# A change to a kernel

A Trainium2 kernel in raw Bass. Each change is traced through the code before it is run; then its result is given, and at the end why.

## The inputs

From the reference program:

~~~python
kernel_name = 'mk_dlrm_tower_d1_rec_r8_03b613'
~~~

The reference program's inputs, by name, type and shape:

~~~text
r_dense_proj: float32 [2048, 128]
ids: int32 [2048, 26]
tbl_0: float32 [12500, 128]
tbl_1: float32 [12500, 128]
tbl_2: float32 [125000, 128]
tbl_3: float32 [1000, 128]
tbl_4: float32 [12500, 128]
tbl_5: float32 [12500, 128]
tbl_6: float32 [12500, 128]
tbl_7: float32 [1250, 128]
tbl_8: float32 [12500, 128]
tbl_9: float32 [1250, 128]
tbl_10: float32 [1250, 128]
tbl_11: float32 [12500, 128]
tbl_12: float32 [1000, 128]
tbl_13: float32 [1000, 128]
tbl_14: float32 [1000, 128]
tbl_15: float32 [1250, 128]
tbl_16: float32 [1000, 128]
tbl_17: float32 [1000, 128]
tbl_18: float32 [1000, 128]
tbl_19: float32 [1000, 128]
tbl_20: float32 [1000, 128]
tbl_21: float32 [1250, 128]
tbl_22: float32 [1250, 128]
tbl_23: float32 [1250, 128]
tbl_24: float32 [12500, 128]
tbl_25: float32 [1250, 128]
W_top1: float32 [607, 512]
b_top1: float32 [512]
W_top2: float32 [512, 256]
b_top2: float32 [256]
W_top3: float32 [256, 1]
~~~

## The kernel

This version passes the check below.

~~~python
import concourse.bass as bass
from concourse import mybir
from contextlib import ExitStack
P = 128
TABLE_ROWS = [12500, 12500, 125000, 1000, 12500, 12500, 12500, 1250, 12500, 1250, 1250, 12500, 1000,
              1000, 1000, 1250, 1000, 1000, 1000, 1000, 1000, 1250, 1250, 1250, 12500, 1250]
BATCH, D, H1, H2 = 2048, 128, 512, 256
FEATURES = len(TABLE_ROWS)
VECS = FEATURES + 1
TILES = BATCH // P
PAIRS = TILES // 2
COLS = 2 * P
HC1, HC2 = H1 // P, H2 // P
STEPS = [([4, 13, 14], 8), ([15, 17, 18], 8), ([19, 20, 21], 8), ([26], 10)]
SEL_P = 125
NSEL = sum(len(fs) for fs, _ in STEPS)
STEP_AT = [sum(len(fs) for fs, _ in STEPS[:q]) for q in range(len(STEPS))]
WIDEST = max(len(fs) for fs, _ in STEPS)
SPREAD_PITCH = COLS + 4
SPREAD_SLOTS = 2
HOT_SLOTS = 3
PAIR_CHUNKS = sum(n for _, n in STEPS)
CHUNK_AT = [sum(n for _, n in STEPS[:q]) for q in range(len(STEPS))]
GROUPS = [[1, 2, 3, 5], [6, 7, 8, 9], [10, 11, 12, 16], [22, 23, 24, 25]]
NGROUPS = len(GROUPS)
NGATHER = sum(len(g) for g in GROUPS)
SLOT_OF_GROUP = [sum(len(g) for g in GROUPS[:k]) for k in range(NGROUPS)]
ORDER = [0] + [f for fs, _ in STEPS for f in fs] + [f for g in GROUPS for f in g]
assert sorted(ORDER) == list(range(VECS))
SEL_POS, GATHER_POS = 1, 1 + NSEL
N_PER = VECS - 1
RECTANGLES = [[(0, 8, 11, 27)],
              [(8, 17, 17, 27), (0, 4, 4, 11), (0, 3, 1, 4)],
              [(17, 22, 22, 27), (8, 12, 12, 17), (4, 8, 8, 11), (4, 7, 5, 8), (8, 11, 9, 12),
               (12, 16, 13, 17), (17, 21, 18, 22), (22, 26, 23, 27)]]
PLACED = []
CHUNK_SIZES = []
for _k, _rectangles in enumerate(RECTANGLES):
    _row = 0
    for _n0, _n1, _m0, _m1 in _rectangles:
        PLACED.append((_k, _row, (_n0, _n1, _m0, _m1)))
        _row += (_n1 - _n0) * (_m1 - _m0)
    CHUNK_SIZES.append(_row)
NPAIRCHUNKS = len(CHUNK_SIZES)
LAST_BY_SP, LAST_BY_ACT, LAST_BY_POOL = (0, 1, 4, 5), (2, 3, 8, 11), (6, 7, 9, 10)
PACK = 16 * len(PLACED)
GRAM_ROWS = 16
PIECES, PIECE_ROWS = 8, 4
VEC_SLOTS = 4
UNIT_USES = HC1 + HC2 + 1
LAST_USES = (PAIRS - 1) * UNIT_USES
DENSE_SLOTS = 3
def pair_row(n, m):
    return D + n * N_PER - n * (n - 1) // 2 + (m - n - 1)
def weight_rows():
    for k, row, (n0, n1, m0, m1) in PLACED:
        for n in range(n0, n1):
            for m in range(max(m0, n + 1), m1):
                a, b = sorted((ORDER[n], ORDER[m]))
                yield k, row + (n - n0) * (m1 - m0) + (m - m0), pair_row(a, b)
def weave(chunks, others):
    out = [step for at, steps in others if at < 0 for step in steps]
    for n, chunk in enumerate(chunks):
        out.append(chunk)
        out += [step for at, steps in others if at == n for step in steps]
    return out
def chunks_of(i, q):
    return [("select", i, q, c) for c in range(STEPS[q][1])]
def evictions(i, q):
    return [("evict", i, q, 0), ("evict", i, q, 1)]
def products_of(t, at):
    return [(at + 3 + 4 * h, [("products", t, p) for p in range(4 * h, 4 * h + 4)] + [("copy", t, h)]) for h in (0, 1)]
def plan():
    out = [("table", k) for k in range(3)] + [("lead",)]
    out += weave(chunks_of(0, 0), [(1, [("table", 3)]), (4, [("table", 4)]), (7, [("table", 5)])]) + evictions(0, 0)
    out += weave(chunks_of(0, 1), [(1, [("table", 6)]), (4, [("table", 7)]), (7, [("table", 8)])]) + evictions(0, 1)
    for i in range(PAIRS):
        a, b, last = 2 * i, 2 * i + 1, i == PAIRS - 1
        others = products_of(b - 2, 0) if i else [(2, [("table", 9)]), (17, [("w1",)])]
        others += [(3, [("group", a, 0)]), (7, evictions(i, 2) + [("group", a, 1)]), (12, [("group", a, 2)]),
                   (16, [("group", a, 3)])]
        if i >= 2:
            others += [(1, [("hidden1", i - 2, 2)]), (5, [("hidden1", i - 2, 3)]), (9, [("hidden2", i - 2, 0)]),
                       (11, [("hidden2", i - 2, 1)]), (14, [("out", i - 2)])]
        out += weave(chunks_of(i, 2) + chunks_of(i, 3), others) + evictions(i, 3)
        if last:
            break
        others = products_of(a, 1)
        others += [(3, [("group", b, 0)]), (6, [("group", b, 1)]), (7, evictions(i + 1, 0)), (10, [("group", b, 2)]),
                   (14, [("group", b, 3)])]
        if i >= 1:
            others += [(2, [("split", i - 1)]), (8, [("hidden1", i - 1, 0)]), (12, [("hidden1", i - 1, 1)])]
        out += weave(chunks_of(i + 1, 0) + chunks_of(i + 1, 1), others) + evictions(i + 1, 1)
    out += [("group", b, 0), ("split", PAIRS - 2)]
    out += [step for _, steps in products_of(a, 0) for step in steps]
    out += [("hidden1", PAIRS - 2, 0), ("group", b, 1)]
    out += [("hidden1", PAIRS - 2, c) for c in (1, 2, 3)]
    out += [("hidden2", PAIRS - 2, 0), ("group", b, 2), ("hidden2", PAIRS - 2, 1), ("out", PAIRS - 2)]
    out += [("group", b, 3), ("dense", PAIRS - 1)]
    out += [step for _, steps in products_of(b, 0) for step in steps] + [("split", PAIRS - 1)]
    out += [("hidden1", PAIRS - 1, c) for c in range(HC1)] + [("hidden2", PAIRS - 1, c) for c in range(HC2)]
    return out + [("out", PAIRS - 1)]
PLAN = plan()
EVICTS = [step[1:] for step in PLAN if step[0] == "evict"]
def evicted(i, q, s):
    return EVICTS.index((i, q, s)) + 1
def chunks_before(i, q):
    return i * PAIR_CHUNKS + CHUNK_AT[q]
def use_of(unit, k):
    return unit * UNIT_USES + k
def dlrm_tower(nc, dense_t, ids_gather, ids_select, tables, w1_pairs, w1_dense_rows, w1_tail_rows, w2, small_cols, out):
    f32, f32r, i32 = mybir.dt.float32, mybir.dt.float32r, mybir.dt.int32
    ALU = mybir.AluOpType
    ACT = mybir.ActivationFunctionType
    ctx = ExitStack()
    with ctx:
        def sb(name, shape, dt=f32):
            return ctx.enter_context(nc.sbuf_tensor(name, shape, dt))
        def bank(name):
            return ctx.enter_context(nc.psum_tensor(name, [P, 512], f32))
        def sem(name):
            return ctx.enter_context(nc.semaphore(name))
        ident = sb("ident", [P, P])
        row8_i, row10_i = sb("row8_i", [P, 8], i32), sb("row10_i", [P, 10], i32)
        row8, row10 = sb("row8", [P, 8]), sb("row10", [P, 10])
        ids_all = sb("ids_all", [P, TILES, FEATURES], i32)
        spread = sb("spread", [P, SPREAD_SLOTS, WIDEST, SPREAD_PITCH], i32)
        onehot = sb("onehot", [P, HOT_SLOTS, WIDEST * COLS], f32r)
        hi8, lo8 = sb("hi8", [P, 9, 8 * D], f32r), sb("lo8", [P, 9, 8 * D], f32r)
        hi10, lo10 = sb("hi10", [P, 10 * D], f32r), sb("lo10", [P, 10 * D], f32r)
        gathered = sb("gathered", [P, 2, NGATHER, D])
        dense = sb("dense", [P, DENSE_SLOTS, COLS])
        vecs = sb("vecs", [P, VEC_SLOTS, P, VECS])
        products_all = sb("products", [P, N_PER, P])
        products = products_all[0:N_PER, :, :]
        packed = sb("packed", [P, NPAIRCHUNKS, COLS])
        packed_hi = sb("packed_hi", [P, NPAIRCHUNKS, COLS], f32r)
        packed_lo = sb("packed_lo", [P, NPAIRCHUNKS, COLS], f32r)
        w1_hi = sb("w1_hi", [P, NPAIRCHUNKS, H1], f32r)
        w1_lo = sb("w1_lo", [P, NPAIRCHUNKS, H1], f32r)
        w1_dense = sb("w1_dense", [P, H1])
        w2_sb = sb("w2_sb", [P, HC1, H2])
        small = sb("small", [P, HC1 + 2 * HC2])
        hidden = sb("hidden", [P, HC1 + HC2, COLS])
        hidden1, hidden2 = hidden[:, 0:HC1, :], hidden[:, HC1:HC1 + HC2, :]
        y = sb("y", [P, TILES])
        raw8_a = vecs[:, 2:4, :, :].rearrange("p s b n -> p (s b n)")[:, 0:6 * 8 * D].rearrange("p (k d) -> p k d", k=6)
        raw8_b = products_all[:, :, :].rearrange("p m b -> p (m b)")[:, 0:3 * 8 * D].rearrange("p (k d) -> p k d", k=3)
        raw10 = hidden[:, :, :].rearrange("p c b -> p (c b)")[:, 0:10 * D]
        w1_raw = products_all[:, :, :].rearrange("p m b -> p (m b)")[:, 0:NPAIRCHUNKS * H1] \
            .rearrange("p (k n) -> p k n", n=H1)
        w1_tail = packed[:, 0:H1 // COLS, :].rearrange("p c b -> p (c b)")
        bank_s = [bank(f"bank_s{k}") for k in range(4)]
        bank_m = bank("bank_m")
        bank_t = bank("bank_t")
        bank_g = [bank(f"bank_g{k}") for k in range(2)]
        s_ident0, s_ident, s_iota, s_rows = sem("s_ident0"), sem("s_ident"), sem("s_iota"), sem("s_rows")
        s_ids, s_small, s_w1d, s_w1p, s_w2 = sem("s_ids"), sem("s_small"), sem("s_w1d"), sem("s_w1p"), sem("s_w2")
        s_raw = [sem(f"s_raw{k}") for k in range(NSEL)]
        s_hi, s_lo = sem("s_hi"), sem("s_lo")
        s_w1_hi, s_w1_lo, s_w1sum = sem("s_w1_hi"), sem("s_w1_lo"), sem("s_w1sum")
        s_spread = [sem(f"s_spread{k}") for k in range(SPREAD_SLOTS)]
        s_dense = [sem(f"s_dense{k}") for k in range(DENSE_SLOTS)]
        s_gath = [[sem(f"s_gath{s}_{g}") for g in range(NGROUPS)] for s in range(2)]
        s_onehot, s_sel, s_ev = sem("s_onehot"), sem("s_sel"), sem("s_ev")
        s_t, s_t_act = sem("s_t"), sem("s_t_act")
        s_g, s_g_act, s_g_dve = sem("s_g"), sem("s_g_act"), sem("s_g_dve")
        s_pack, s_pack_act, s_pack_pool = sem("s_pack"), sem("s_pack_act"), sem("s_pack_pool")
        s_packed_hi, s_packed_lo = sem("s_packed_hi"), sem("s_packed_lo")
        s_mlp, s_m_act = sem("s_mlp"), sem("s_m_act")
        s_out = sem("s_out")
        block = ctx.enter_context(nc.Block())
        def table_of(k):
            if k < 9:
                return hi8[:, k, :], lo8[:, k, :], (raw8_a[:, k, :] if k < 6 else raw8_b[:, k - 6, :]), 8
            return hi10[:, :], lo10[:, :], raw10, 10
        def selected_bank(q, j):
            return bank_s[2 * (q % 2) + j // 2], (j % 2) * COLS
        def mlp_bank(use):
            return bank_m if use < LAST_USES else bank_s[(use - LAST_USES) % 4]
        def load_table(engine, k):
            f = [f for fs, _ in STEPS for f in fs][k]
            _, _, raw, chunks = table_of(k)
            src = tables[f - 1].rearrange("(p c) d -> p (c d)", c=chunks)
            lead = SEL_P // 16 * 16
            engine.dma_start(raw[0:lead, :], src[0:lead, :]).then_inc(s_raw[k], 16)
            engine.dma_start(raw[lead:SEL_P, :], src[lead:SEL_P, :]).then_inc(s_raw[k], 16)
        def pack_part(engine, t, n):
            k, row, (n0, n1, m0, m1) = PLACED[n]
            s = t % 2
            return engine.dma_start(packed[row:row + (n1 - n0) * (m1 - m0), k, s * P:(s + 1) * P],
                                    products[n0:n1, m0 - 1:m1 - 1, :])
        @block.sync
        def _(sp):
            def load_spread(u):
                i, q = divmod(u, len(STEPS))
                n = len(STEPS[q][0])
                if u >= SPREAD_SLOTS:
                    pi, pq = divmod(u - SPREAD_SLOTS, len(STEPS))
                    sp.wait_ge(s_onehot, chunks_before(pi, pq) + STEPS[pq][1])
                sp.dma_start(spread[:, u % SPREAD_SLOTS, 0:n, 0:COLS],
                             ids_select[i:i + 1, STEP_AT[q]:STEP_AT[q] + n, :].to_broadcast([P, n, COLS])) \
                    .then_inc(s_spread[u % SPREAD_SLOTS], 16)
            def load_dense(i):
                if i >= DENSE_SLOTS:
                    sp.wait_ge(s_mlp, use_of(i - DENSE_SLOTS, HC1 - 1) + 1)
                sp.dma_start(dense[:, i % DENSE_SLOTS, :], dense_t[:, i * COLS:(i + 1) * COLS]) \
                    .then_inc(s_dense[i % DENSE_SLOTS], 16)
            def pack(t):
                sp.wait_ge(s_g_act, 2 * t + 2)
                sp.wait_ge(s_g_dve, 2 * t + 2)
                if t >= 2 and t % 2 == 0:
                    sp.wait_ge(s_packed_lo, t // 2)
                for n in range(len(PLACED)):
                    if t < TILES - 1 or n in LAST_BY_SP:
                        pack_part(sp, t, n).then_inc(s_pack, 16)
            sp.dma_start(ids_all[:, :, :], ids_gather).then_inc(s_ids, 16)
            for q in range(3):
                if q < 2:
                    load_spread(q)
                for k in range(3 * q, 3 * q + 3):
                    load_table(sp, k)
            load_spread(2)
            load_table(sp, 9)
            load_dense(0)
            sp.dma_start(w1_dense[:, :], w1_dense_rows).then_inc(s_w1d, 16)
            sp.dma_start(w1_tail, w1_tail_rows).then_inc(s_w1d, 16)
            sp.dma_start(w2_sb[:, :, :], w2).then_inc(s_w2, 16)
            sp.dma_start(small[:, :], small_cols).then_inc(s_small, 16)
            load_dense(1)
            sp.wait_ge(s_lo, 9)
            sp.dma_start(w1_raw, w1_pairs).then_inc(s_w1p, 16)
            for i in range(PAIRS):
                load_spread(4 * i + 3)
                if i + 1 < PAIRS:
                    load_spread(4 * i + 4)
                if i > 0:
                    pack(2 * i - 1)
                if i + 1 < PAIRS:
                    load_spread(4 * i + 5)
                    load_spread(4 * i + 6)
                if i + 2 < PAIRS:
                    load_dense(i + 2)
                pack(2 * i)
            pack(TILES - 1)
            sp.wait_ge(s_m_act, use_of(PAIRS - 1, UNIT_USES - 1) + 1)
            sp.dma_start(out.rearrange("(p t) o -> p (t o)", t=TILES), y[:, :]).then_inc(s_out, 16)
            sp.wait_ge(s_out, 16)
        @block.gpsimd
        def _(pool):
            pool.memset(ident[:, :], 0.0).then_inc(s_ident0, 1)
            pool.iota(row8_i[:, :], pattern=[[1, 8]], base=0, channel_multiplier=8).then_inc(s_iota, 1)
            pool.iota(row10_i[:, :], pattern=[[1, 10]], base=0, channel_multiplier=10).then_inc(s_iota, 1)
            pool.wait_ge(s_ident0, 1)
            pool.affine_select(out=ident[:, :], in_=ident[:, :], compare_op=ALU.not_equal, fill=1.0,
                               base=0, pattern=[[-1, P]], channel_multiplier=1).then_inc(s_ident, 1)
            pool.wait_ge(s_ids, 16)
            for t in range(TILES):
                for g, features in enumerate(GROUPS):
                    if t >= 2:
                        pool.wait_ge(s_t, (t - 2) * NGROUPS + g + 1)
                    for j, f in enumerate(features):
                        pool.indirect_dma_start(
                            out=gathered[:, t % 2, SLOT_OF_GROUP[g] + j, :], out_offset=None, in_=tables[f - 1][:, :],
                            in_offset=bass.IndirectOffsetOnAxis(ap=ids_all[:, t, f - 1:f], axis=0)) \
                            .then_inc(s_gath[t % 2][g], 16)
            pool.wait_ge(s_g_act, 2 * TILES)
            pool.wait_ge(s_g_dve, 2 * TILES)
            for n in LAST_BY_POOL:
                pack_part(pool, TILES - 1, n).then_inc(s_pack_pool, 16)
        @block.tensor
        def _(pe):
            def select(i, q, c):
                features, chunks = STEPS[q]
                if c == 0:
                    if i > 0 or q >= 2:
                        before = (i, q - 2) if q >= 2 else (i - 1, q + 2)
                        pe.wait_ge(s_ev, evicted(*before, 1))
                    if i == 0:
                        pe.wait_ge(s_hi, STEP_AT[q] + len(features))
                        pe.wait_ge(s_lo, STEP_AT[q] + len(features))
                number = chunks_before(i, q) + c
                pe.wait_ge(s_onehot, number + 1)
                for j in range(len(features)):
                    hi, lo, _, _ = table_of(STEP_AT[q] + j)
                    dst, at = selected_bank(q, j)
                    for part in (hi, lo):
                        last = nc.tensor.matmul(dst[:, at:at + COLS], part[0:SEL_P, c * D:(c + 1) * D],
                                                onehot[0:SEL_P, number % HOT_SLOTS, j * COLS:(j + 1) * COLS],
                                                start=part is hi and c == 0 and at == 0,
                                                stop=part is lo and c == chunks - 1, skip_group_check=True)
                last.then_inc(s_sel, 1)
            def group(t, g):
                u = t * NGROUPS + g
                if u == 0:
                    pe.wait_ge(s_ident, 1)
                if u >= 1:
                    pe.wait_ge(s_t_act, u)
                n = len(GROUPS[g])
                pe.wait_ge(s_gath[t % 2][g], 16 * n * (t // 2 + 1))
                for j in range(n):
                    last = nc.tensor.transpose(bank_t[:, j * P:(j + 1) * P],
                                               gathered[:, t % 2, SLOT_OF_GROUP[g] + j, :], ident[:, :])
                last.then_inc(s_t, 1)
            def multiply(t, piece):
                i, s = divmod(t, 2)
                h, rows = piece // 4, range(piece % 4 * PIECE_ROWS, (piece % 4 + 1) * PIECE_ROWS)
                if piece == 0:
                    pe.wait_ge(s_t_act, (t + 1) * NGROUPS)
                    pe.wait_ge(s_ev, evicted(i, 3, s))
                if piece % 4 == 0 and t >= 1:
                    pe.wait_ge(s_g_act, 2 * t + h - 1)
                    pe.wait_ge(s_g_dve, 2 * t + h - 1)
                for r in rows:
                    for j in range(4):
                        b = h * 64 + j * GRAM_ROWS + r
                        last = nc.tensor.matmul(bank_g[h][32 * j:32 * j + N_PER, r * N_PER:(r + 1) * N_PER],
                                                vecs[:, t % VEC_SLOTS, b, 0:N_PER], vecs[:, t % VEC_SLOTS, b, 1:VECS],
                                                start=True, stop=True)
                if piece % 4 == 3:
                    last.then_inc(s_g, 1)
            def dense_part(unit, c):
                nc.tensor.matmul(mlp_bank(use_of(unit, c))[:, 0:COLS], w1_dense[:, c * P:(c + 1) * P],
                                 dense[:, unit % DENSE_SLOTS, :], start=True, stop=False)
            def last_dense(unit):
                pe.wait_ge(s_ev, len(EVICTS))
                for c in range(HC1):
                    dense_part(unit, c)
            def hidden1_part(unit, c):
                use = use_of(unit, c)
                dst = mlp_bank(use)[:, 0:COLS]
                if c == 0:
                    if unit == 0:
                        pe.wait_ge(s_w1sum, 1)
                        pe.wait_ge(s_w1_lo, 1)
                    pe.wait_ge(s_packed_lo, unit + 1)
                if 0 < use < LAST_USES:
                    pe.wait_ge(s_m_act, use)
                if use < LAST_USES:
                    dense_part(unit, c)
                for k, rows in enumerate(CHUNK_SIZES):
                    for n, (w, x) in enumerate(((w1_hi, packed_hi), (w1_lo, packed_hi), (w1_hi, packed_lo))):
                        last = nc.tensor.matmul(dst, w[0:rows, k, c * P:(c + 1) * P], x[0:rows, k, :],
                                                start=False, stop=k == NPAIRCHUNKS - 1 and n == 2)
                last.then_inc(s_mlp, 1)
            def hidden2_part(unit, c):
                use = use_of(unit, HC1 + c)
                if unit == 0 and c == 0:
                    pe.wait_ge(s_w2, 16)
                if c > 0:
                    pe.wait_ge(s_m_act, use if use < LAST_USES else use - 3)
                for k in range(HC1):
                    if c == 0:
                        pe.wait_ge(s_m_act, use if use < LAST_USES else use_of(unit, k) + 1)
                    last = nc.tensor.matmul(mlp_bank(use)[:, 0:COLS], w2_sb[:, k, c * P:(c + 1) * P],
                                            hidden1[:, k, :], start=k == 0, stop=k == HC1 - 1)
                last.then_inc(s_mlp, 1)
            def out_part(unit):
                use = use_of(unit, UNIT_USES - 1)
                if unit == 0:
                    pe.wait_ge(s_small, 16)
                pe.wait_ge(s_m_act, use)
                for s in range(COLS // P):
                    for k in range(HC2):
                        last = nc.tensor.matmul(mlp_bank(use)[:, s:s + 1], hidden2[:, k, s * P:(s + 1) * P],
                                                small[:, HC1 + HC2 + k:HC1 + HC2 + k + 1], start=k == 0, stop=k == HC2 - 1)
                last.then_inc(s_mlp, 1)
            for step in PLAN:
                if step[0] == "select":
                    select(*step[1:])
                elif step[0] == "group":
                    group(*step[1:])
                elif step[0] == "products":
                    multiply(*step[1:])
                elif step[0] == "dense":
                    last_dense(*step[1:])
                elif step[0] == "hidden1":
                    hidden1_part(*step[1:])
                elif step[0] == "hidden2":
                    hidden2_part(*step[1:])
                elif step[0] == "out":
                    out_part(*step[1:])
        @block.scalar
        def _(act):
            def store(dst, src):
                return nc.scalar.activation(dst, src, ACT.Copy)
            def split_table(k):
                hi, _, raw, _ = table_of(k)
                act.wait_ge(s_raw[k], 32)
                store(hi[0:SEL_P, :], raw[0:SEL_P, :]).then_inc(s_hi, 1)
            def evict(i, q, s):
                act.wait_ge(s_sel, chunks_before(i, q) + STEPS[q][1])
                t = 2 * i + s
                if i == 1:
                    act.wait_ge(s_lo, NSEL)
                elif i > 1:
                    act.wait_ge(s_g, 2 * (t - VEC_SLOTS) + 2)
                n = len(STEPS[q][0])
                pos = SEL_POS + STEP_AT[q]
                j = 0
                while j < n:
                    src, at = selected_bank(q, j)
                    run = min(n - j, 2 - at // COLS)
                    last = store(vecs[:, t % VEC_SLOTS, :, pos + j:pos + j + run].rearrange("p b n -> p n b"),
                                 src[:, at:at + run * COLS].rearrange("p (n b) -> p n b", n=run)[:, :, s * P:(s + 1) * P])
                    j += run
                last.then_inc(s_ev, 1)
            def store_group(t, g):
                i, s = divmod(t, 2)
                u = t * NGROUPS + g
                n, pos = len(GROUPS[g]), GATHER_POS + SLOT_OF_GROUP[g]
                act.wait_ge(s_t, u + 1)
                if g == 0:
                    if t >= VEC_SLOTS:
                        act.wait_ge(s_g, 2 * (t - VEC_SLOTS) + 2)
                    act.wait_ge(s_dense[i % DENSE_SLOTS], 16 * (i // DENSE_SLOTS + 1))
                    store(vecs[:, t % VEC_SLOTS, :, 0], dense[:, i % DENSE_SLOTS, s * P:(s + 1) * P])
                store(vecs[:, t % VEC_SLOTS, :, pos:pos + n].rearrange("p b n -> p n b"),
                      bank_t[:, 0:n * P].rearrange("p (n b) -> p n b", n=n)).then_inc(s_t_act, 1)
            def store_products(t, h):
                if h == 0:
                    if t > 0:
                        act.wait_ge(s_pack, PACK * t)
                    else:
                        act.wait_ge(s_w1_lo, 1)
                act.wait_ge(s_g, 2 * t + h + 1)
                for j in (0, 1):
                    b = h * 64 + j * GRAM_ROWS
                    last = store(products[:, :, b:b + GRAM_ROWS],
                                 bank_g[h][32 * j:32 * j + N_PER, 0:GRAM_ROWS * N_PER]
                                 .rearrange("p (r m) -> p m r", r=GRAM_ROWS))
                last.then_inc(s_g_act, 1)
            def split(unit):
                if unit == PAIRS - 1:
                    act.wait_ge(s_g_dve, 2 * TILES)
                    act.wait_ge(s_g_act, 2 * TILES)
                    for n in LAST_BY_ACT:
                        pack_part(act, TILES - 1, n).then_inc(s_pack_act, 16)
                    act.wait_ge(s_pack, PACK * (TILES - 1) + 16 * len(LAST_BY_SP))
                    act.wait_ge(s_pack_act, 16 * len(LAST_BY_ACT))
                    act.wait_ge(s_pack_pool, 16 * len(LAST_BY_POOL))
                else:
                    act.wait_ge(s_pack, PACK * 2 * (unit + 1))
                if unit > 0:
                    act.wait_ge(s_mlp, use_of(unit - 1, HC1 - 1) + 1)
                for k, rows in enumerate(CHUNK_SIZES):
                    last = store(packed_hi[0:rows, k, :], packed[0:rows, k, :])
                last.then_inc(s_packed_hi, 1)
            def relu(use, dst, col):
                act.wait_ge(s_mlp, use + 1)
                nc.scalar.activation(dst, mlp_bank(use)[:, 0:COLS], ACT.Relu, bias=small[:, col:col + 1]).then_inc(s_m_act, 1)
            def hidden_part(unit, k):
                if unit == 0 and k == 0:
                    act.wait_ge(s_small, 16)
                    act.wait_ge(s_lo, NSEL)
                relu(use_of(unit, k), hidden[:, k, :], k)
            def out_part(unit):
                use = use_of(unit, UNIT_USES - 1)
                act.wait_ge(s_mlp, use + 1)
                store(y[:, 2 * unit:2 * unit + 2], mlp_bank(use)[:, 0:2]).then_inc(s_m_act, 1)
            for step in PLAN:
                if step[0] == "evict":
                    evict(*step[1:])
                elif step[0] == "group":
                    store_group(*step[1:])
                elif step[0] == "copy":
                    store_products(*step[1:])
                elif step[0] == "table":
                    split_table(*step[1:])
                elif step[0] == "w1":
                    act.wait_ge(s_w1p, 16)
                    store(w1_hi[:, :, :], w1_raw).then_inc(s_w1_hi, 1)
                elif step[0] == "split":
                    split(*step[1:])
                elif step[0] == "hidden1":
                    hidden_part(*step[1:])
                elif step[0] == "hidden2":
                    hidden_part(step[1], HC1 + step[2])
                elif step[0] == "out":
                    out_part(*step[1:])
        @block.vector
        def _(dve):
            dve.wait_ge(s_iota, 2)
            nc.vector.tensor_copy(row8[:, :], row8_i[:, :])
            nc.vector.tensor_copy(row10[:, :], row10_i[:, :]).then_inc(s_rows, 1)
            dve.wait_ge(s_rows, 1)
            def split_table(k):
                hi, lo, raw, _ = table_of(k)
                dve.wait_ge(s_hi, k + 1)
                nc.vector.tensor_tensor(lo[0:SEL_P, :], raw[0:SEL_P, :], hi[0:SEL_P, :].bitcast(f32),
                                        ALU.subtract).then_inc(s_lo, 1)
            def build(number):
                if number >= PAIRS * PAIR_CHUNKS:
                    return
                i, rest = divmod(number, PAIR_CHUNKS)
                q = max(q for q in range(len(STEPS)) if CHUNK_AT[q] <= rest)
                c, u, n = rest - CHUNK_AT[q], i * len(STEPS) + q, len(STEPS[q][0])
                if c == 0:
                    dve.wait_ge(s_spread[u % SPREAD_SLOTS], 16 * (u // SPREAD_SLOTS + 1))
                if number >= HOT_SLOTS:
                    dve.wait_ge(s_sel, number - HOT_SLOTS + 1)
                rows = row8 if STEPS[q][1] == 8 else row10
                nc.vector.tensor_scalar(
                    onehot[0:SEL_P, number % HOT_SLOTS, 0:n * COLS].rearrange("p (k b) -> p k b", k=n),
                    spread[0:SEL_P, u % SPREAD_SLOTS, 0:n, 0:COLS],
                    rows[0:SEL_P, c:c + 1], None, ALU.is_equal).then_inc(s_onehot, 1)
            def store_products(t, h):
                if h == 0 and t > 0:
                    dve.wait_ge(s_pack, PACK * t)
                dve.wait_ge(s_g, 2 * t + h + 1)
                for j in (2, 3):
                    b = h * 64 + j * GRAM_ROWS
                    last = nc.vector.tensor_copy(products[:, :, b:b + GRAM_ROWS],
                                                 bank_g[h][32 * j:32 * j + N_PER, 0:GRAM_ROWS * N_PER]
                                                 .rearrange("p (r m) -> p m r", r=GRAM_ROWS))
                last.then_inc(s_g_dve, 1)
            def split(unit):
                dve.wait_ge(s_packed_hi, unit + 1)
                for k, rows in enumerate(CHUNK_SIZES):
                    last = nc.vector.tensor_tensor(packed_lo[0:rows, k, :], packed[0:rows, k, :],
                                                   packed_hi[0:rows, k, :].bitcast(f32), ALU.subtract)
                last.then_inc(s_packed_lo, 1)
            def split_weights():
                dve.wait_ge(s_w1d, 32)
                nc.vector.tensor_tensor(w1_dense[:, :], w1_dense[:, :], w1_tail, ALU.add).then_inc(s_w1sum, 1)
                dve.wait_ge(s_w1_hi, 1)
                nc.vector.tensor_tensor(w1_lo[:, :, :], w1_raw, w1_hi[:, :, :].bitcast(f32), ALU.subtract) \
                    .then_inc(s_w1_lo, 1)
            for step in PLAN:
                if step[0] == "select":
                    i, q, c = step[1:]
                    build(chunks_before(i, q) + c + HOT_SLOTS)
                elif step[0] == "table":
                    split_table(*step[1:])
                elif step[0] == "lead":
                    for number in range(HOT_SLOTS):
                        build(number)
                elif step[0] == "w1":
                    split_weights()
                elif step[0] == "copy":
                    store_products(*step[1:])
                elif step[0] == "split":
                    split(*step[1:])
def kernel(**inputs):
    import numpy as np
    from concourse import bacc
    from concourse.bass_utils import run_bass_kernel_spmd
    nc = bacc.Bacc("TRN2", target_bir_lowering=False, num_devices=1, dynamic_dma_scratch_size=4096)
    arrays, aps = {}, {}
    def give(name, a):
        a = np.ascontiguousarray(a)
        arrays[f"in_{name}"] = a
        aps[name] = nc.dram_tensor(f"in_{name}", a.shape, mybir.dt.from_np(a.dtype), kind="ExternalInput").ap()
        return aps[name]
    ids = np.asarray(inputs["ids"]).reshape(P, TILES, FEATURES)
    columns = ids.transpose(2, 1, 0)
    selected = [f - 1 for fs, _ in STEPS for f in fs]
    ids_select = columns[selected].reshape(NSEL, PAIRS, COLS).transpose(1, 0, 2)
    dense_t = np.asarray(inputs["r_dense_proj"]).reshape(P, TILES, D).transpose(2, 1, 0).reshape(D, BATCH)
    w1 = np.asarray(inputs["W_top1"])
    w1_pairs = np.zeros((P, NPAIRCHUNKS, H1), w1.dtype)
    for k, row, at in weight_rows():
        w1_pairs[row, k] = w1[at]
    small = np.concatenate([np.asarray(inputs["b_top1"]).reshape(HC1, P), np.asarray(inputs["b_top2"]).reshape(HC2, P),
                            np.asarray(inputs["W_top3"]).reshape(HC2, P)]).T
    tables = [give(f"tbl_{f}", inputs[f"tbl_{f}"]) for f in range(FEATURES)]
    out = nc.dram_tensor("out_y", (BATCH, 1), mybir.dt.float32, kind="ExternalOutput").ap()
    dlrm_tower(nc, give("dense_t", dense_t), give("ids_gather", ids), give("ids_select", ids_select), tables,
               give("w1_pairs", w1_pairs), give("w1_dense", w1[0:D]), give("w1_tail", w1[D + VECS * N_PER // 2:]),
               give("w2", np.asarray(inputs["W_top2"]).reshape(HC1, P, H2).transpose(1, 0, 2)), give("small", small), out)
    r = run_bass_kernel_spmd(nc, [arrays], core_ids=[0])
    return r.results[0]["out_y"]
~~~

## The check

Each version is built for the chip and then run in the instruction-level simulator with its race detector on. The run must end, and the outputs must be finite and agree with the reference within bounds. A version can fail by a data race, a semaphore race, a deadlock, NaN or inf, wrong values, a read of memory that it has not written, or a refusal by the build. The simulator fills memory that was never written with NaN and refuses most reads of bytes that still belong to an earlier tile. The race detector takes semaphore waits and drains, with what follows from them, as order. Queue order serves between TensorE's matmuls and transposes, except in the row-tile case below; on another engine it does not order a compute instruction's write after an earlier compute instruction's read, whatever the distance. It also counts as data races, when nothing orders them, two engines on one PSUM bank and 32-partition quadrant, reads included; two matmuls from different row tiles of one tiling mode into one bank and quadrant; and two Pool instructions in which different Q7 cores both read or both write the same 16 partitions, the cores being counted from each operand's start partition. A wait on an engine's compute instruction covers its earlier compute instructions. Most reads of SBUF or PSUM bytes last written under another tensor's name are refused, padding included.

## Change 1, to the kernel above

~~~diff
--- before.py
+++ after.py
@@ -42,8 +42,8 @@
         _row += (_n1 - _n0) * (_m1 - _m0)
     CHUNK_SIZES.append(_row)
 NPAIRCHUNKS = len(CHUNK_SIZES)
-LAST_BY_SP, LAST_BY_ACT, LAST_BY_POOL = (0, 1, 4, 5), (2, 3, 8, 11), (6, 7, 9, 10)
-PACK = 16 * len(PLACED)
+BY_SP, BY_ACT = (0, 1, 4, 5, 6, 7, 8, 9), (2, 3, 10, 11)
+LAST_BY_SP, LAST_BY_ACT, LAST_BY_POOL = (0, 1, 4, 5), (2, 3, 10, 11), (6, 7, 8, 9)
 GRAM_ROWS = 16
 PIECES, PIECE_ROWS = 8, 4
 VEC_SLOTS = 4
@@ -60,16 +60,22 @@
                 yield k, row + (n - n0) * (m1 - m0) + (m - m0), pair_row(a, b)
 def weave(chunks, others):
     out = [step for at, steps in others if at < 0 for step in steps]
-    for n, chunk in enumerate(chunks):
-        out.append(chunk)
-        out += [step for at, steps in others if at == n for step in steps]
+    n = -1
+    for step in chunks:
+        out.append(step)
+        if step[0] == "select":
+            n += 1
+            out += [other for at, others_there in others if at == n for other in others_there]
     return out
 def chunks_of(i, q):
-    return [("select", i, q, c) for c in range(STEPS[q][1])]
+    out = [("select", i, q, c) for c in range(STEPS[q][1])]
+    u = i * len(STEPS) + q + SPREAD_SLOTS
+    return out[:6] + ([("spread", u)] if u < PAIRS * len(STEPS) else []) + out[6:]
 def evictions(i, q):
     return [("evict", i, q, 0), ("evict", i, q, 1)]
 def products_of(t, at):
-    return [(at + 3 + 4 * h, [("products", t, p) for p in range(4 * h, 4 * h + 4)] + [("copy", t, h)]) for h in (0, 1)]
+    return [(at + p, [("products", t, p)] + ([("copy", t, p // 4)] if p % 4 == 3 else []) + ([("pack", t)] if p == 7 else []))
+            for p in range(PIECES)]
 def plan():
     out = [("table", k) for k in range(3)] + [("lead",)]
     out += weave(chunks_of(0, 0), [(1, [("table", 3)]), (4, [("table", 4)]), (7, [("table", 5)])]) + evictions(0, 0)
@@ -89,7 +95,7 @@
         others += [(3, [("group", b, 0)]), (6, [("group", b, 1)]), (7, evictions(i + 1, 0)), (10, [("group", b, 2)]),
                    (14, [("group", b, 3)])]
         if i >= 1:
-            others += [(2, [("split", i - 1)]), (8, [("hidden1", i - 1, 0)]), (12, [("hidden1", i - 1, 1)])]
+            others += [(4, [("split", i - 1)]), (9, [("hidden1", i - 1, 0)]), (13, [("hidden1", i - 1, 1)])]
         out += weave(chunks_of(i + 1, 0) + chunks_of(i + 1, 1), others) + evictions(i + 1, 1)
     out += [("group", b, 0), ("split", PAIRS - 2)]
     out += [step for _, steps in products_of(a, 0) for step in steps]
@@ -132,7 +138,6 @@
         dense = sb("dense", [P, DENSE_SLOTS, COLS])
         vecs = sb("vecs", [P, VEC_SLOTS, P, VECS])
         products_all = sb("products", [P, N_PER, P])
-        products = products_all[0:N_PER, :, :]
         packed = sb("packed", [P, NPAIRCHUNKS, COLS])
         packed_hi = sb("packed_hi", [P, NPAIRCHUNKS, COLS], f32r)
         packed_lo = sb("packed_lo", [P, NPAIRCHUNKS, COLS], f32r)
@@ -165,7 +170,8 @@
         s_onehot, s_sel, s_ev = sem("s_onehot"), sem("s_sel"), sem("s_ev")
         s_t, s_t_act = sem("s_t"), sem("s_t_act")
         s_g, s_g_act, s_g_dve = sem("s_g"), sem("s_g_act"), sem("s_g_dve")
-        s_pack, s_pack_act, s_pack_pool = sem("s_pack"), sem("s_pack_act"), sem("s_pack_pool")
+        s_pack, s_pack_act = [sem(f"s_pack{s}") for s in range(2)], [sem(f"s_pack_act{s}") for s in range(2)]
+        s_pack_pool = sem("s_pack_pool")
         s_packed_hi, s_packed_lo = sem("s_packed_hi"), sem("s_packed_lo")
         s_mlp, s_m_act = sem("s_mlp"), sem("s_m_act")
         s_out = sem("s_out")
@@ -185,22 +191,24 @@
             lead = SEL_P // 16 * 16
             engine.dma_start(raw[0:lead, :], src[0:lead, :]).then_inc(s_raw[k], 16)
             engine.dma_start(raw[lead:SEL_P, :], src[lead:SEL_P, :]).then_inc(s_raw[k], 16)
+        def products(t):
+            return products_all[32 * (t % 2):32 * (t % 2) + N_PER, :, :]
         def pack_part(engine, t, n):
             k, row, (n0, n1, m0, m1) = PLACED[n]
             s = t % 2
             return engine.dma_start(packed[row:row + (n1 - n0) * (m1 - m0), k, s * P:(s + 1) * P],
-                                    products[n0:n1, m0 - 1:m1 - 1, :])
+                                    products(t)[n0:n1, m0 - 1:m1 - 1, :])
+        def load_spread(engine, u):
+            i, q = divmod(u, len(STEPS))
+            n = len(STEPS[q][0])
+            if u >= SPREAD_SLOTS:
+                pi, pq = divmod(u - SPREAD_SLOTS, len(STEPS))
+                engine.wait_ge(s_onehot, chunks_before(pi, pq) + STEPS[pq][1])
+            engine.dma_start(spread[:, u % SPREAD_SLOTS, 0:n, 0:COLS],
+                             ids_select[i:i + 1, STEP_AT[q]:STEP_AT[q] + n, :].to_broadcast([P, n, COLS])) \
+                .then_inc(s_spread[u % SPREAD_SLOTS], 16)
         @block.sync
         def _(sp):
-            def load_spread(u):
-                i, q = divmod(u, len(STEPS))
-                n = len(STEPS[q][0])
-                if u >= SPREAD_SLOTS:
-                    pi, pq = divmod(u - SPREAD_SLOTS, len(STEPS))
-                    sp.wait_ge(s_onehot, chunks_before(pi, pq) + STEPS[pq][1])
-                sp.dma_start(spread[:, u % SPREAD_SLOTS, 0:n, 0:COLS],
-                             ids_select[i:i + 1, STEP_AT[q]:STEP_AT[q] + n, :].to_broadcast([P, n, COLS])) \
-                    .then_inc(s_spread[u % SPREAD_SLOTS], 16)
             def load_dense(i):
                 if i >= DENSE_SLOTS:
                     sp.wait_ge(s_mlp, use_of(i - DENSE_SLOTS, HC1 - 1) + 1)
@@ -211,16 +219,14 @@
                 sp.wait_ge(s_g_dve, 2 * t + 2)
                 if t >= 2 and t % 2 == 0:
                     sp.wait_ge(s_packed_lo, t // 2)
-                for n in range(len(PLACED)):
-                    if t < TILES - 1 or n in LAST_BY_SP:
-                        pack_part(sp, t, n).then_inc(s_pack, 16)
+                for n in BY_SP if t < TILES - 1 else LAST_BY_SP:
+                    pack_part(sp, t, n).then_inc(s_pack[t % 2], 16)
             sp.dma_start(ids_all[:, :, :], ids_gather).then_inc(s_ids, 16)
             for q in range(3):
                 if q < 2:
-                    load_spread(q)
+                    load_spread(sp, q)
                 for k in range(3 * q, 3 * q + 3):
                     load_table(sp, k)
-            load_spread(2)
             load_table(sp, 9)
             load_dense(0)
             sp.dma_start(w1_dense[:, :], w1_dense_rows).then_inc(s_w1d, 16)
@@ -230,19 +236,10 @@
             load_dense(1)
             sp.wait_ge(s_lo, 9)
             sp.dma_start(w1_raw, w1_pairs).then_inc(s_w1p, 16)
-            for i in range(PAIRS):
-                load_spread(4 * i + 3)
-                if i + 1 < PAIRS:
-                    load_spread(4 * i + 4)
-                if i > 0:
-                    pack(2 * i - 1)
-                if i + 1 < PAIRS:
-                    load_spread(4 * i + 5)
-                    load_spread(4 * i + 6)
-                if i + 2 < PAIRS:
-                    load_dense(i + 2)
-                pack(2 * i)
-            pack(TILES - 1)
+            for t in range(TILES):
+                pack(t)
+                if t % 2 == 1 and t // 2 + 2 < PAIRS:
+                    load_dense(t // 2 + 2)
             sp.wait_ge(s_m_act, use_of(PAIRS - 1, UNIT_USES - 1) + 1)
             sp.dma_start(out.rearrange("(p t) o -> p (t o)", t=TILES), y[:, :]).then_inc(s_out, 16)
             sp.wait_ge(s_out, 16)
@@ -419,28 +416,32 @@
                       bank_t[:, 0:n * P].rearrange("p (n b) -> p n b", n=n)).then_inc(s_t_act, 1)
             def store_products(t, h):
                 if h == 0:
-                    if t > 0:
-                        act.wait_ge(s_pack, PACK * t)
-                    else:
+                    if t > 1:
+                        act.wait_ge(s_pack[t % 2], 16 * len(BY_SP) * (t // 2))
+                        act.wait_ge(s_pack_act[t % 2], 16 * len(BY_ACT) * (t // 2))
+                    elif t == 0:
                         act.wait_ge(s_w1_lo, 1)
                 act.wait_ge(s_g, 2 * t + h + 1)
                 for j in (0, 1):
                     b = h * 64 + j * GRAM_ROWS
-                    last = store(products[:, :, b:b + GRAM_ROWS],
+                    last = store(products(t)[:, :, b:b + GRAM_ROWS],
                                  bank_g[h][32 * j:32 * j + N_PER, 0:GRAM_ROWS * N_PER]
                                  .rearrange("p (r m) -> p m r", r=GRAM_ROWS))
                 last.then_inc(s_g_act, 1)
+            def pack(t):
+                act.wait_ge(s_g_act, 2 * t + 2)
+                act.wait_ge(s_g_dve, 2 * t + 2)
+                if t >= 2 and t % 2 == 0:
+                    act.wait_ge(s_packed_lo, t // 2)
+                for n in BY_ACT if t < TILES - 1 else LAST_BY_ACT:
+                    pack_part(act, t, n).then_inc(s_pack_act[t % 2], 16)
             def split(unit):
                 if unit == PAIRS - 1:
-                    act.wait_ge(s_g_dve, 2 * TILES)
-                    act.wait_ge(s_g_act, 2 * TILES)
-                    for n in LAST_BY_ACT:
-                        pack_part(act, TILES - 1, n).then_inc(s_pack_act, 16)
-                    act.wait_ge(s_pack, PACK * (TILES - 1) + 16 * len(LAST_BY_SP))
-                    act.wait_ge(s_pack_act, 16 * len(LAST_BY_ACT))
                     act.wait_ge(s_pack_pool, 16 * len(LAST_BY_POOL))
-                else:
-                    act.wait_ge(s_pack, PACK * 2 * (unit + 1))
+                for s in range(2):
+                    last = unit == PAIRS - 1 and s == 1
+                    act.wait_ge(s_pack[s], 16 * (len(BY_SP) * unit + len(LAST_BY_SP if last else BY_SP)))
+                    act.wait_ge(s_pack_act[s], 16 * (len(BY_ACT) * unit + len(LAST_BY_ACT if last else BY_ACT)))
                 if unit > 0:
                     act.wait_ge(s_mlp, use_of(unit - 1, HC1 - 1) + 1)
                 for k, rows in enumerate(CHUNK_SIZES):
@@ -465,6 +466,10 @@
                     store_group(*step[1:])
                 elif step[0] == "copy":
                     store_products(*step[1:])
+                elif step[0] == "pack":
+                    pack(*step[1:])
+                elif step[0] == "spread":
+                    load_spread(act, *step[1:])
                 elif step[0] == "table":
                     split_table(*step[1:])
                 elif step[0] == "w1":
@@ -505,12 +510,13 @@
                     spread[0:SEL_P, u % SPREAD_SLOTS, 0:n, 0:COLS],
                     rows[0:SEL_P, c:c + 1], None, ALU.is_equal).then_inc(s_onehot, 1)
             def store_products(t, h):
-                if h == 0 and t > 0:
-                    dve.wait_ge(s_pack, PACK * t)
+                if h == 0 and t > 1:
+                    dve.wait_ge(s_pack[t % 2], 16 * len(BY_SP) * (t // 2))
+                    dve.wait_ge(s_pack_act[t % 2], 16 * len(BY_ACT) * (t // 2))
                 dve.wait_ge(s_g, 2 * t + h + 1)
                 for j in (2, 3):
                     b = h * 64 + j * GRAM_ROWS
-                    last = nc.vector.tensor_copy(products[:, :, b:b + GRAM_ROWS],
+                    last = nc.vector.tensor_copy(products(t)[:, :, b:b + GRAM_ROWS],
                                                  bank_g[h][32 * j:32 * j + N_PER, 0:GRAM_ROWS * N_PER]
                                                  .rearrange("p (r m) -> p m r", r=GRAM_ROWS))
                 last.then_inc(s_g_dve, 1)
~~~

### Trace

1. The diff, in order.
 - Constants: `PACK` goes; `BY_SP` has 8 parts, `BY_ACT` 4; the `LAST_*` sets are reshuffled.
 - `weave` counts only `select` steps. `chunks_of` inserts `("spread", u)` after chunk 5. `products_of` places one piece per chunk and adds a `pack` step.
 - `split`, `hidden1` positions 2, 8, 12 become 4, 9, 13.
 - `products` becomes a function: partitions 0..25 for even tiles, 32..57 for odd ones.
 - `s_pack`, `s_pack_act` become pairs by tile parity.
 - `load_spread` is shared; u = 2 onward moves from SP to ACT.
 - SP loop: pack(t) in order, `load_dense` after odd t.
 - ACT/DVE `store_products` wait for tile t-2; ACT gains `pack`; `split` waits on both parities.

2. Names and counts. `PLACED` holds 1+3+8 = 12 parts. `BY_SP` and `BY_ACT` cover 0..11 once; the three `LAST_*` sets also cover 0..11 once. No printed line still reads `PACK` or uses `products` as an array: `raw8_b` and `w1_raw` use `products_all`. PE and DVE loops have no branch for `pack` or `spread`, so they skip them. Two more semaphores fit; no buffer grows.

3. Operands of the odd slot. `store(products(t)[...])` writes 26 partitions from 32, reading PSUM at 32j. Quadrant-start operands of 26 partitions are ordinary on ScalarE and VectorE, with a single tensor input. The DMA source slices dim 0 only (32+n0 onward), as the Trainium skill asks of SBUF DMA patterns. Legal.

4. Does the spread wait on ACT deadlock? `engine.wait_ge(s_onehot, chunks_before(pi, pq) + STEPS[pq][1])` needs the whole step u-2 built, but the step sits after chunk 5. DVE builds number+3 at each select. With 8 chunks, chunk 7 is built at select 4, before the spread. With 10 chunks (q=3), chunk 9 is built at DVE's select 6, one step past ACT's blocked place. That build waits `s_sel` through chunk 6. PE's select 6 needs the one-hot built at select 3 and nothing from ACT after the spread, since c is not 0. In the first weave chunk 5 is n=13 and carries no other step, so PE and DVE both reach select 6. No cycle.

5. Is the spread in time and unraced? DVE first wants spread u at chunk 5 (or 7) of step u-1; ACT issues it in step u-2. First trip: u=2 waits `s_onehot` 8, then increments `s_spread[0]` from 16 to 32; DVE waits 16*(2//2+1) = 32. Last: step (7,1) issues u=31; (7,2) would give 32 and is filtered. The overwrite of slot u%2 follows the last build that read it, and that build followed the preceding spread's 16, so counts of two transfers cannot mix.

6. Initial products over `w1_raw`. Tile 0 on ACT waits `s_w1_lo`, which follows `s_w1_hi`; tile 1 on ACT comes later on the same queue after that satisfied wait. DVE has no such wait at t=0 or 1, and its write follows its own `w1_lo` read; queue order does not serve. Piece 3 sits at n=4 of the weave of (1,0). PE there has passed select number 38, waiting `s_onehot` 39. Build(38) runs at DVE's select 35; `w1` comes after select 33. So `dve.wait_ge(s_g, 1)` covers `w1_lo`, and also the earlier `raw8_b` reads. For t=1, `s_g` 3 is later still. Closed by the one-hot chain.

7. Tile t-2 reuse of `products`. Middle trip t=6: both engines wait `s_pack[0]` 16*8*3 = 384 and `s_pack_act[0]` 16*4*3 = 192. Tiles 0, 2, 4 give exactly those. Tile 6's transfers wait `s_g_act` and `s_g_dve` 14, hence after those waits; no foreign increment can fill the count. t=15: 896 and 448 from the seven tiles 1..13.

8. Reuse of `packed`. Even t waits `s_packed_lo` t//2 on both SP and ACT, which covers ACT's and DVE's reads of the previous pair. Odd tiles follow on the same queues behind that wait. Pool's share of tile 15 waits `s_g_dve` 32; DVE's split(6) precedes copy(15,1), so it is covered. For tile 0, `w1_tail` in `packed` was read by DVE before its copy(0,1), covered by `s_g_dve` 2.

9. `split` counts. unit 0: 128 and 64 for each parity. unit 7: s=0 wants 16*(56+8) = 1024 and 512; s=1 wants 16*(56+4) = 960 and 16*(28+4) = 512, plus pool 64. SP's tile 15 adds 4 parts, ACT's 4, pool's 4. Matches. Can tile 14 add before split(6) looks? Tile 14 waits `s_packed_lo` 7, which is after split(6).

10. Plan order around split. Iteration i: products(2i-1) at n=0..7 of the first weave, with pack at 7; split(i-1) at 4 in the second; products(2i) at 1..8, with pack(2i) at 8, whose `s_packed_lo` ≥ i comes from DVE's split at 4. ACT split also needs `s_mlp` of hidden1(i-2,3), at n=5 of the first weave. hidden1(i-1,0) at 9 follows. MLP uses stay in ascending order: c0, c1 there, c2 and c3 at 1 and 5 next, hidden2 at 9, 11, out at 14.

11. Earlier products versus their inputs. Piece 0 of 2i at n=1 waits `s_t_act` (t+1)*4, from group (a,3) at n=16 of the weave before, and `s_ev` for (i,3,s), placed at its end. Piece 0 and piece 4 still wait both readers of `bank_g`, value 2t+h-1, so no bank is written while being read.

12. SP loop. load_dense(2) follows pack(1), in iteration 1; group(4,0) needs it in iteration 2. load_dense(3), after pack(3) in iteration 2, waits hidden1(0,3) at n=5 of that weave; group(6,0) needs it in iteration 3. Last, load_dense(7) after t=11, for group(14,0) in iteration 7. Nothing PE needs for those hidden steps waits on SP's later packs.

13. Tail. split(6), products(14) with pack(14), then products(15), pack(15), split(7). Pack(14) on ACT needs DVE's split(6) and copy(14,1), both earlier in the plan. No loop forms.

14. Weighing: no fault was found. The riskiest access is DVE's unguarded first write of `products` over `w1_raw`, closed by `pe.wait_ge(s_onehot, number + 1)` ahead of piece 3; the riskiest wait is ACT's spread in the 10-chunk step, closed by PE's and DVE's free path to select 6. The forecast is a pass.

Verdict before the run: it passes the check (chance of passing: 88 in 100).

### Result

The version passed the check. It also gave the right result on a Trainium2 chip.

## Why change 1 passed

A near version failed with a semaphore race:

~~~text
SemaphoreRace: Activation (I-5905) waits for semaphore $145 s_pack >= 128, which can be met by SP (I-86) (incremented it to 16), SP (I-87) (incremented it to 32), SP (I-88) (incremented it to 48), SP (I-89) (incremented it to 64), SP (I-90) (incremented it to 80), SP (I-91) (incremented it to 96), SP (I-92) (incremented it to 112), SP (I-93) (incremented it to 128) and also by SP (I-96) (incremented it to 144), SP (I-97) (incremented it to 160), SP (I-98) (incremented it to 176), SP (I-99) (incremented it to 192), SP (I-100) (incremented it to 208), SP (I-101) (incremented it to 224), SP (I-102) (incremented it to 240), SP (I-103) (incremented it to 256): on hardware the wait may pass after  [cut]
~~~

From that version to this one (the hunks that bear on the fault; one other is left out):

~~~diff
--- before.py
+++ after.py
@@ -171,5 +171,6 @@
         s_t, s_t_act = sem("s_t"), sem("s_t_act")
         s_g, s_g_act, s_g_dve = sem("s_g"), sem("s_g_act"), sem("s_g_dve")
-        s_pack, s_pack_act, s_pack_pool = sem("s_pack"), sem("s_pack_act"), sem("s_pack_pool")
+        s_pack, s_pack_act = [sem(f"s_pack{s}") for s in range(2)], [sem(f"s_pack_act{s}") for s in range(2)]
+        s_pack_pool = sem("s_pack_pool")
         s_packed_hi, s_packed_lo = sem("s_packed_hi"), sem("s_packed_lo")
         s_mlp, s_m_act = sem("s_mlp"), sem("s_m_act")
@@ -220,5 +221,5 @@
                     sp.wait_ge(s_packed_lo, t // 2)
                 for n in BY_SP if t < TILES - 1 else LAST_BY_SP:
-                    pack_part(sp, t, n).then_inc(s_pack, 16)
+                    pack_part(sp, t, n).then_inc(s_pack[t % 2], 16)
             sp.dma_start(ids_all[:, :, :], ids_gather).then_inc(s_ids, 16)
             for q in range(3):
@@ -417,6 +418,6 @@
                 if h == 0:
                     if t > 1:
-                        act.wait_ge(s_pack, 16 * len(BY_SP) * (t - 1))
-                        act.wait_ge(s_pack_act, 16 * len(BY_ACT) * (t - 1))
+                        act.wait_ge(s_pack[t % 2], 16 * len(BY_SP) * (t // 2))
+                        act.wait_ge(s_pack_act[t % 2], 16 * len(BY_ACT) * (t // 2))
                     elif t == 0:
                         act.wait_ge(s_w1_lo, 1)
@@ -434,12 +435,12 @@
                     act.wait_ge(s_packed_lo, t // 2)
                 for n in BY_ACT if t < TILES - 1 else LAST_BY_ACT:
-                    pack_part(act, t, n).then_inc(s_pack_act, 16)
+                    pack_part(act, t, n).then_inc(s_pack_act[t % 2], 16)
             def split(unit):
                 if unit == PAIRS - 1:
                     act.wait_ge(s_pack_pool, 16 * len(LAST_BY_POOL))
-                act.wait_ge(s_pack, 16 * len(BY_SP) * (2 * unit + 1)
-                            + 16 * len(LAST_BY_SP if unit == PAIRS - 1 else BY_SP))
-                act.wait_ge(s_pack_act, 16 * len(BY_ACT) * (2 * unit + 1)
-                            + 16 * len(LAST_BY_ACT if unit == PAIRS - 1 else BY_ACT))
+                for s in range(2):
+                    last = unit == PAIRS - 1 and s == 1
+                    act.wait_ge(s_pack[s], 16 * (len(BY_SP) * unit + len(LAST_BY_SP if last else BY_SP)))
+                    act.wait_ge(s_pack_act[s], 16 * (len(BY_ACT) * unit + len(LAST_BY_ACT if last else BY_ACT)))
                 if unit > 0:
                     act.wait_ge(s_mlp, use_of(unit - 1, HC1 - 1) + 1)
@@ -511,6 +512,6 @@
             def store_products(t, h):
                 if h == 0 and t > 1:
-                    dve.wait_ge(s_pack, 16 * len(BY_SP) * (t - 1))
-                    dve.wait_ge(s_pack_act, 16 * len(BY_ACT) * (t - 1))
+                    dve.wait_ge(s_pack[t % 2], 16 * len(BY_SP) * (t // 2))
+                    dve.wait_ge(s_pack_act[t % 2], 16 * len(BY_ACT) * (t // 2))
                 dve.wait_ge(s_g, 2 * t + h + 1)
                 for j in (2, 3):
~~~

The easiest place to break was the reuse wait on `products`. With two slots, tile t-1's transfers may be in flight while `store_products(t, 0)` waits for tile t-2's.

The near version counted both tiles on one semaphore. At t=2 its `act.wait_ge(s_pack, 16 * len(BY_SP) * (t - 1))` asks for 128. The message shows that wait met by eight SP transfers raising the count to 128 and also by eight more raising it to 256. Only SP's `pack` raises `s_pack`, by eight parts a tile, so these are tile 0's and tile 1's parts. Tile 1's early increments could stand in for tile 0's unfinished ones, and the store would then overwrite rows still being read. The rule is on the Trainium skill's DMA page: two DMAs in flight on one semaphore can fill each other's count, and completion is not FIFO.

Here `pack_part(sp, t, n).then_inc(s_pack[t % 2], 16)` splits the count by parity, and the wait asks `16 * len(BY_SP) * (t // 2)`. Tile t itself adds next to that semaphore, and `pack` first waits `s_g_act` and `s_g_dve` at 2t+2, which follow both engines' reuse waits. In `split`, the next pair stays behind `s_packed_lo`.

The trace in hindsight. The forecast was right. Step 7 decided it: it traced the reuse wait by parity and showed that tile 6's transfers wait for 14 on `s_g_act` and `s_g_dve`, so "no foreign increment can fill the count". Step 9 does the same for `split`. The recounts hold: 384 and 192 at t=6, 896 and 448 at t=15, 1024, 960, 512 and 64 at the last split.

One false step: step 1 says "the `LAST_*` sets are reshuffled", but `LAST_BY_SP` stays (0, 1, 4, 5); only the other two change. Step 3's "slices dim 0 only" is loose: `products(t)[n0:n1, m0 - 1:m1 - 1, :]` also slices dim 1, but the partitions come from dim 0 alone, so its verdict of legal stands.

The result settles the doubts of steps 4 and 6 for this version: the spread wait does not deadlock, and the first write over `w1_raw` is ordered. Step 14 ranks those two above the parity wait, where the near version failed.

To carry over. When a buffer filled or drained by DMA goes from one slot to two, check whether the next slot's transfers can count towards a cumulative wait on the shared semaphore; give each slot its own semaphore and confirm that, for every wait on it, an increment the wait does not count lies behind that wait or behind the increments it counts.
